# A change to a kernel

A Trainium2 kernel in raw Bass. Each change is traced through the code before it is run; then its result is given, and at the end why.

## The inputs

The reference program's inputs, by name, type and shape:

~~~text
L0_attn_x: float32 [4, 1024, 256]
L0_attn_W_in: float32 [1024, 256]
L0_attn_conv_w: float32 [512, 1, 3]
L0_attn_conv_b: float32 [512]
L0_attn_W_xproj: float32 [96, 512]
L0_attn_W_dt: float32 [512, 64]
L0_attn_b_dt: float32 [512]
L0_attn_A_log: float32 [16]
L0_attn_D: float32 [512]
L0_attn_W_out: float32 [256, 512]
L0_ffn_router_w: float32 [8, 256]
L0_ffn_router_b: float32 [8]
L0_ffn_expert_w: float32 [8, 256, 256]
L0_ffn_expert_b: float32 [8, 256]
L1_attn_wq: float32 [256, 1024]
L1_attn_wk: float32 [256, 1024]
L1_attn_wv: float32 [256, 1024]
L1_attn_wo: float32 [1024, 256]
L1_attn_proj: float32 [64, 64]
L1_attn_w1: float32 [256, 1024]
L1_attn_b1: float32 [1024]
L1_attn_w2: float32 [1024, 256]
L1_attn_b2: float32 [256]
L1_attn_g1: float32 [256]
L1_attn_beta1: float32 [256]
L1_attn_g2: float32 [256]
L1_attn_beta2: float32 [256]
L1_ffn_wqkv: float32 [2, 256, 1536]
L1_ffn_q_scale: float32 [2, 64]
L1_ffn_k_scale: float32 [2, 64]
L1_ffn_wo: float32 [2, 512, 256]
L1_ffn_ln_g: float32 [2, 256]
L1_ffn_ln_b: float32 [2, 256]
L1_ffn_w1: float32 [2, 256, 1364]
L1_ffn_b1: float32 [2, 1364]
L1_ffn_w2: float32 [2, 682, 256]
L1_ffn_b2: float32 [2, 256]
~~~

## The kernel

This version passes the check below. Parts that the changes do not touch are left out, as marked.

~~~python
import concourse.bass as bass
from concourse import mybir
from contextlib import ExitStack
import numpy as np
FP32 = mybir.dt.float32
BF16 = mybir.dt.bfloat16
ALU = mybir.AluOpType
ACT = mybir.ActivationFunctionType
AX = mybir.AxisListType
P = 128
B, L, D = 4, 1024, 256
T = B * L
KD = D // P
BLK = 512
TB = BLK // P
NBLK = T // BLK
NT = T // P
LP = L + 1
EPS = 1e-5
HID, NS, RANK = 512, 16, 64
CT = HID // P
E = 8
H1, DH = 16, 64
FF1 = 1024
H2 = 8
INNER = H2 * DH
HID2 = int(D * 4 * 2 / 3)
MASKED = -1e30
class Turn:
    def __init__(self, pair, side):
        self.pair, self.side = pair, side
        self.i = pair * 2 + side
    def next(self):
        return Turn(self.pair, 1) if self.side == 0 else Turn(self.pair + 1, 0)
    def before(self):
        return Turn(self.pair, 0) if self.side else Turn(self.pair - 1, 1)
# ... lines 37 to 40 left out
    def __init__(self, sem, per=1, credit=0):
        self.sem, self.per, self.credit = sem, per, credit * per
    def at(self, i, k=None):
        return i * self.per + (self.credit + (self.per if k is None else k))
class Transfers:
    def __init__(self, sems, per=1, credit=0):
        self.sems, self.per, self.credit = sems, 16 * per, 16 * per * credit
    def at(self, turn, back=0):
        return turn.pair * self.per + (self.credit + self.per * (1 - back))
    def total(self, pairs):
        return self.credit + self.per * pairs
def give_credit(eng, *counts):
    for c in counts:
        for sem in (c.sems if isinstance(c, Transfers) else [c.sem]):
            eng.sem_inc(sem, c.credit)
class Scope:
    def __init__(self, nc, ctx, tag):
        self.nc, self.ctx, self.tag, self.sems = nc, ctx, tag, []
# ... lines 59 to 64 left out
    def sb(self, name, shape, dt=FP32):
        return self.ctx.enter_context(self.nc.sbuf_tensor(f"{self.tag}_{name}", shape, dt))
    def ps(self, name, shape, dt=FP32):
        return self.ctx.enter_context(self.nc.psum_tensor(f"{self.tag}_{name}", shape, dt))
    def sem(self, name):
        self.sems.append(self.nc.alloc_semaphore(f"{self.tag}_{name}"))
        return self.sems[-1]
    def counter(self, name, per=1, credit=0):
        return Counter(self.sem(name), per, credit)
    def transfer(self, name, per=1, credit=0):
        return Transfers([self.sem(f"{name}{s}") for s in range(2)], per, credit)
# ... lines 76 to 78 left out
        self.loaded, self.total = nc.alloc_semaphore(f"{tag}_loaded"), 0
    def sb(self, name, shape, dt=FP32):
        return self.memory.enter_context(self.nc.sbuf_tensor(f"{self.tag}_{name}", shape, dt))
def tiles_of(rows):
    return rows.rearrange("(t p) d -> p t d", p=P)
def block_rows(stream, turn, shift=0):
# ... lines 85 to 89 left out
        last = nc.vector.bn_stats(sums[:, t, :], x[:, t, :])
# ... lines 91 to 94 left out
        last = nc.vector.bn_aggr(mv[:, t, :], sums[:, t, :])
# ... lines 96 to 103 left out
        last = nc.vector.tensor_scalar(out[:, t, :], x[:, t, :], mv[:, t, 0:1], rstd[:, t:t + 1],
                                       ALU.subtract, ALU.mult)
# ... lines 106 to 109 left out
def state_space_stage(nc, tag, w, src, dst, ident):
# ... lines 111 to 114 left out
    SLOTS = 3
# ... lines 116 to 139 left out
        state = s.sb("state", [P, 2, CT, BLK])
# ... lines 141 to 150 left out
        x_in, after_in = [s.sem(f"x_in{k}") for k in range(SLOTS)], s.sem("after_in")
# ... lines 152 to 157 left out
        tp_ready, hT_ready = s.counter("tp_ready", per=KD), s.counter("hT_ready", per=KD)
# ... lines 159 to 173 left out
        state_ready = s.counter("state_ready", per=CT, credit=2)
# ... lines 175 to 182 left out
        pairs = [low, high]
        FIRST, END = -20, NS * N + 11
        def rows(stream, k):
            return stream[k * BLK:(k + 1) * BLK, :]
# ... lines 187 to 192 left out
            def load(k):
                sp.wait_ge(out_ready.sem, out_ready.at(k - SLOTS))
                sp.dma_start(x[:, k % SLOTS, :, :], tiles_of(rows(src, k))).then_inc(x_in[k % SLOTS], 16)
# ... lines 196 to 755 left out
class MoeWeights(Weights):
    def __init__(self, nc, memory, tag, w):
        super().__init__(nc, memory, tag)
        self.w, self.total = w, 16 * 4
# ... lines 760 to 764 left out
        self.rank = self.sb("rank", [P, E])
    def load(self, sp):
        w = self.w
        sp.dma_start(self.router[:, :, :], w["router"].rearrange("(k p) n -> p k n", p=P)).then_inc(self.loaded, 16)
        sp.dma_start(self.router_b[:, :], w["router_b"].partition_broadcast(P)).then_inc(self.loaded, 16)
        sp.dma_start(self.rank[:, :], w["rank"].partition_broadcast(P)).then_inc(self.loaded, 16)
        sp.dma_start(self.expert_b[:, :], w["expert_b"]).then_inc(self.loaded, 16)
        sp.dma_start(self.experts[:, :, :], w["experts"].rearrange("(k p) n -> p k n", p=P)).then_inc(self.experts_in, 16)
def moe_stage(nc, tag, own, src, dst, ident, upcoming):
    with ExitStack() as ctx:
# ... lines 775 to 777 left out
        experts, router, router_b, expert_b, rank = own.experts, own.router, own.router_b, own.expert_b, own.rank
# ... lines 779 to 784 left out
        best, total, key_max = s.sb("best", [P, TB]), s.sb("total", [P, TB]), s.sb("key_max", [P, TB])
# ... lines 786 to 796 left out
        x_in = s.transfer("x_in")
        sums_ready, mv_ready = s.counter("sums_ready", per=2), s.counter("mv_ready")
        eps_added, rstd_ready, n_ready = s.counter("eps_added"), s.counter("rstd_ready"), s.counter("n_ready")
        tp_ready, hT_ready = s.counter("tp_ready"), s.counter("hT_ready", credit=1)
# ... lines 801 to 807 left out
        y_out = s.transfer("y_out", credit=1)
        block = ctx.enter_context(nc.Block())
        @block.sync
        def _(sp):
            def load(turn):
                sp.dma_start(x[:, turn.side, :, :], flat_rows(src, turn)).then_inc(x_in.sems[turn.side], 16)
# ... lines 814 to 859 left out
        def _(dve):
# ... lines 861 to 906 left out
            def gate_columns(turn):
                dve.wait_ge(gateT_made.sem, gateT_made.at(turn.i))
                nc.vector.tensor_copy(gateT[0:E, turn.side, :], small[0:E, :]).then_inc(gateT_ready.sem, 1)
# ... lines 910 to 920 left out
            dve.wait_ge(own.loaded, own.total)
# ... lines 922 to 927 left out
        def _(pe):
            def transposes(turn):
                pe.wait_ge(n_ready.sem, n_ready.at(turn.i))
                pe.wait_ge(hT_ready.sem, hT_ready.at(turn.i - 1))
# ... lines 932 to 935 left out
            def route(turn):
                pe.wait_ge(hT_ready.sem, hT_ready.at(turn.i))
# ... lines 938 to 948 left out
            def tile(turn, t):
# ... lines 950 to 957 left out
                for pair in range(PAIRS):
                    if t:
                        pe.wait_ge(sum_ready.sem, sum_ready.at(turn.i, (t - 1) * E + 2 * pair + 2))
                    else:
                        pe.wait_ge(sum_ready.sem, sum_ready.at(turn.i - 1, (TB - 1) * E + 2 * pair + 2))
# ... lines 963 to 978 left out
            pe.wait_ge(own.loaded, own.total)
# ... lines 980 to 982 left out
            pe.wait_ge(own.experts_in, 16)
            turns(pe, NBLK, body)
# ... lines 985 to 997 stand in the diff
            sp.dma_start(self.wT[:, j, :, :], w[name].rearrange("(r p) d -> p r d", p=P)).then_inc(self.loaded, 16)
        for j in range(2):
            sp.dma_start(self.proj[j * DH:(j + 1) * DH, :], w["proj"]).then_inc(self.loaded, 16)
# ... lines 1001 to 1034 stand in the diff
        pc = [s.ps(f"pc{k}", [P, 512]) for k in range(3)]
        pt = s.ps("pt", [P, 512])
        score_banks = [pb[0], pb[1], pc[0], pc[1]]
# ... lines 1038 to 1045 stand in the diff
        tp_ready, hT_ready = s.counter("tp_ready"), s.counter("hT_ready", credit=1)
        proj_ready, exp_ready = s.counter("proj_ready", per=6), s.counter("exp_ready", per=4)
        min_ready, phi_ready = s.counter("min_ready", per=4), s.counter("phi_ready", per=4, credit=1)
# ... lines 1049 to 1061 stand in the diff
                at = turn.i * P
# ... lines 1063 to 1089 stand in the diff
            for side in range(2):
                sp.wait_ge(y_out.sems[side], y_out.total(NT // 2))
        @block.gpsimd
        def _(pool):
# ... lines 1094 to 1100 stand in the diff
                i = turn.i
                pool.wait_ge(mv_ready.sem, mv_ready.at(i))
                nc.gpsimd.tensor_tensor(rstd[:, :], mv[:, :, 1], eps[:, :], ALU.add).then_inc(eps_added.sem, 1)
# ... lines 1104 to 1106 left out
                nc.gpsimd.tensor_tensor(rstd2[:, :], mv[:, :, 1], rstd[:, :], ALU.mult).then_inc(eps_added.sem, 1)
                pool.wait_ge(eps_added.sem, eps_added.at(i, 2))
                nc.gpsimd.tensor_tensor(rstd2[:, :], rstd2[:, :], rstd[:, :], ALU.mult).then_inc(eps_added.sem, 1)
                pool.wait_ge(eps_added.sem, eps_added.at(i, 3))
# ... lines 1111 to 1126 stand in the diff
                nc.scalar.activation(wqk[:, j, k, g * 512:(g + 1) * 512], pa[f % 2][:, :], ACT.Copy).then_inc(folded_read.sem, 1)
            def grow(turn):
                for g in range(4):
                    act.wait_ge(proj_ready.sem, proj_ready.at(turn.i, g + 1))
                    act.wait_ge(phi_ready.sem, phi_ready.at(turn.i if g >= 2 else turn.i - 1, g - 1 if g >= 2 else g + 3))
                    nc.scalar.activation(grown[:, g % 2, :], pa[g % 2][:, :], ACT.Exp).then_inc(exp_ready.sem, 1)
            def values(turn, g):
                act.wait_ge(proj_ready.sem, proj_ready.at(turn.i, 5 + g))
                heads = H1 // 2
                nc.scalar.activation(v[:, turn.side, g * heads:(g + 1) * heads, 0:DH],
                                                pa[g][:, :].rearrange("p (h d) -> p h d", d=DH), ACT.Copy).then_inc(v_ready.sem, 1)
            def body(turn, before, more, more2):
# ... lines 1139 to 1158 stand in the diff
            values(Turn(0, 0), 0)
            values(Turn(0, 0), 1)
# ... lines 1161 to 1167 stand in the diff
            def front(turn):
                dve.wait_ge(rstd_ready.sem, rstd_ready.at(turn.i))
                nc.vector.tensor_scalar(h[:, turn.side, :], x[:, turn.side, 0, :], mv[:, 0, 0:1],
                                                   rstd[:, 0:1], ALU.subtract, ALU.mult).then_inc(h_ready.sem, 1)
                dve.wait_ge(h_ready.sem, h_ready.at(turn.i))
                dve.wait_ge(rstd2_ready.sem, rstd2_ready.at(turn.i))
                nc.vector.tensor_scalar(n[:, :], h[:, turn.side, :], rstd2[:, 0:1], None, ALU.mult).then_inc(n_ready.sem, 1)
            def hidden(turn):
                dve.wait_ge(tp_ready.sem, tp_ready.at(turn.i))
                for k in range(KD):
                    last = nc.vector.tensor_scalar(hT[:, k, :], pt[:, k * P:(k + 1) * P], gain[:, k:k + 1],
                                                   offset[:, k:k + 1], ALU.mult, ALU.add)
                last.then_inc(hT_ready.sem, 1)
            def features(turn):
                for g in range(4):
                    dve.wait_ge(exp_ready.sem, exp_ready.at(turn.i, g + 1))
                    nc.vector.tensor_scalar(grown[:, g % 2, :], grown[:, g % 2, :], 1.0, None, ALU.min).then_inc(min_ready.sem, 1)
                    dve.wait_ge(min_ready.sem, min_ready.at(turn.i, g + 1))
                    nc.vector.scalar_tensor_tensor(
# ... lines 1187 to 1192 stand in the diff
                dve.wait_ge(y_out.sems[turn.side], y_out.at(turn, back=1))
                nc.vector.tensor_tensor(y[:, turn.side, :], h_keep[:, :], pt[:, 0:D], ALU.add).then_inc(y_ready.sem, 1)
            def body(turn, before, more, more2):
                i = turn.i
                if before:
                    residual(turn.before())
                if more:
                    hidden(turn.next())
                for g in (2, 3, 0, 1):
                    dve.wait_ge(st_ready.sem, st_ready.at(i, (g + 2) % 4 + 1))
                    nc.vector.tensor_tensor(
# ... lines 1204 to 1234 stand in the diff
            dve.wait_ge(own.loaded, own.total)
            dve.wait_ge(zeroed.sem, zeroed.at(0))
            for j in range(2):
                half = slice(j * DH, (j + 1) * DH)
                last = nc.vector.tensor_copy(proj2[half, half], own.proj[half, :])
            last.then_inc(proj_laid.sem, 1)
            dve.wait_ge(consts.sem, consts.at(0))
            statistics(Turn(0, 0))
# ... lines 1243 to 1248 stand in the diff
            residual(Turn(NT // 2 - 1, 1))
        @block.tensor
        def _(pe):
            pe.wait_ge(own.loaded, own.total)
# ... lines 1253 to 1262 left out
            def transposes(turn):
                pe.wait_ge(n_ready.sem, n_ready.at(turn.i))
                pe.wait_ge(hT_ready.sem, hT_ready.at(turn.i - 1))
                pe.wait_ge(y_ready.sem, y_ready.at(turn.i - 2))
# ... lines 1267 to 1269 left out
            def queries_keys(turn):
                pe.wait_ge(hT_ready.sem, hT_ready.at(turn.i))
                for g in range(4):
                    if g < 2:
                        pe.wait_ge(v_ready.sem, v_ready.at(turn.i - 1, g + 1))
                    else:
                        pe.wait_ge(phi_ready.sem, phi_ready.at(turn.i, g - 1))
                    for r in range(GP):
                        cols = slice((g % 2 * GP + r) * P, (g % 2 * GP + r + 1) * P)
# ... lines 1279 to 1282 left out
            def values(turn, g):
                pe.wait_ge(phi_ready.sem, phi_ready.at(turn.i, 3 + g))
# ... lines 1285 to 1288 left out
            def scores_of(turn, g):
                i, side = turn.i, turn.side
                for j in range(2):
# ... lines 1292 to 1298 stand in the diff
                        ins = nc.tensor.matmul(score_banks[2 * g + j][:, a * P:(a + 1) * P],
                                               qkT[half, side, 1, g * GP + a, :],
                                               qkT[half, side, 0, g * GP + a, :], start=True, stop=True)
                        if a == GP - 1:
                            ins.then_inc(st_ready.sem, 1)
            def body(turn, before, more, more2):
# ... lines 1305 to 1356 stand in the diff
            transposes(Turn(0, 0))
            queries_keys(Turn(0, 0))
# ... lines 1359 to 1361 left out
class FfnWeights(Weights):
# ... lines 1363 to 1365 left out
        self.total = 16 * 6
# ... lines 1367 to 1372 left out
    def load(self, sp):
        w = self.w
        sp.dma_start(self.w1[:, :, :], w["w1"].rearrange("(k p) n -> p k n", p=P)).then_inc(self.loaded, 16)
        sp.dma_start(self.w2[:, :, :], w["w2"].rearrange("(m p) n -> p m n", p=P)).then_inc(self.loaded, 16)
        sp.dma_start(self.b1[:, :, :], w["b1"].rearrange("p (g m) -> p g m", m=self.b1.shape[2])).then_inc(self.loaded, 16)
        sp.dma_start(self.b2[:, :], w["b2"].partition_broadcast(P)).then_inc(self.loaded, 16)
        for v, to in ((w["gain"], self.gain), (w["offset"], self.offset)):
            sp.dma_start(to[:, :], v.rearrange("(k p) -> p k", p=P),
                         allow_slow_non_contiguous=True).then_inc(self.loaded, 16)
def ffn_stage(nc, tag, glu, own, src, shift_src, add_src, out_flat, out_padded, norm_out, ident, upcoming):
# ... lines 1383 to 1386 left out
    with ExitStack() as ctx:
# ... lines 1388 to 1393 left out
        add = s.sb("add", [P, 2, TB, D]) if add_src is not None else None
# ... lines 1395 to 1408 left out
        x_in = s.transfer("x_in", per=1 + 2 * shift_src + (add_src is not None))
# ... lines 1410 to 1413 left out
        hT_ready = s.counter("hT_ready", credit=1)
# ... lines 1415 to 1419 left out
        y_ready = s.counter("y_ready", per=TB, credit=2)
        y_out = s.transfer("y_out", per=(out_flat is not None) + (out_padded is not None and not norm_out), credit=1)
# ... lines 1422 to 1429 left out
        def _(sp):
            def load(turn):
                if shift_src:
                    sp.dma_start(xs[:, turn.side, :, 0:D // 2], block_rows(src, turn)[:, :, 0:D // 2]).then_inc(x_in.sems[turn.side], 16)
                    sp.dma_start(xs[:, turn.side, :, D // 2:D],
                                         block_rows(src, turn, 1)[:, :, D // 2:D]).then_inc(x_in.sems[turn.side], 16)
                    sp.dma_start(x[:, turn.side, :, :], block_rows(src, turn)).then_inc(x_in.sems[turn.side], 16)
                else:
                    sp.dma_start(x[:, turn.side, :, :], flat_rows(src, turn)).then_inc(x_in.sems[turn.side], 16)
                if add_src is not None:
                    sp.dma_start(add[:, turn.side, :, :], flat_rows(add_src, turn)).then_inc(x_in.sems[turn.side], 16)
# ... lines 1441 to 1467 left out
        def _(pool):
# ... lines 1469 to 1475 left out
            def body(turn, more):
# ... lines 1477 to 1481 left out
                first = nc.gpsimd.tensor_tensor(res[:, :, :], x[:, turn.side, :, :], b2_all, ALU.add)
# ... lines 1483 to 1496 left out
        def _(act_eng):
# ... lines 1498 to 1500 left out
            def body(turn, more):
                for m, width in enumerate(widths):
                    if glu:
# ... lines 1504 to 1509 left out
                        bank = up[2 * (m % 2) + (width == P)]
# ... lines 1511 to 1585 left out
        def _(pe):
# ... lines 1587 to 1594 left out
            def body(turn, more):
                pe.wait_ge(hT_ready.sem, hT_ready.at(turn.i))
                for m, width in enumerate(widths):
# ... lines 1598 to 1602 left out
                    for g in range(1 + (glu and width == P)):
                        bank = up[2 * (m % 2) + g] if glu else up[m % 4]
# ... lines 1605 to 1628 left out
class WindowConstants(Weights):
    def __init__(self, nc, memory, tag, w):
        super().__init__(nc, memory, tag)
        self.w, self.total = w, 16
        self.masks = self.sb("masks", [P, 3, 2 * P])
    def load(self, sp):
        w = self.w
        sp.dma_start(self.masks[:, :, :], w["masks"].rearrange("p (a n) -> p a n", n=2 * P)).then_inc(self.loaded, 16)
class WindowWeights(Weights):
    def __init__(self, nc, memory, tag, w, shared, first):
        super().__init__(nc, memory, tag)
        self.w, self.total, self.shared, self.first = w, 16 * 8, shared, first
# ... lines 1641 to 1643 left out
    def load(self, sp):
        w = self.w
        if self.first:
            self.shared.load(sp)
        sp.dma_start(self.wqkv[:, :, :], w["wqkv"].rearrange("(k p) n -> p k n", p=P)).then_inc(self.loaded, 16)
        sp.dma_start(self.wo[:, :, :], w["wo"].rearrange("(r p) n -> p r n", p=P)).then_inc(self.loaded, 16)
        for at, vec in ((0, "q_scale"), (1, "k_scale")):
            sp.dma_start(self.scales[:, at * DH:(at + 1) * DH], w[vec].partition_broadcast(P)).then_inc(self.loaded, 16)
            for j in range(2):
                to = (2 + at) * DH + j * (DH // 2)
                sp.dma_start(self.scales[:, to:to + DH // 2],
                             w[vec][(1 - j) * (DH // 2):(2 - j) * (DH // 2)].partition_broadcast(P))\
                  .then_inc(self.loaded, 16)
def window_attention_stage(nc, tag, own, src, dst, ident, upcoming):
    PR = H2 // 2
    with ExitStack() as ctx:
# ... lines 1660 to 1662 left out
        masks = own.shared.masks
# ... lines 1664 to 1677 left out
        den, rden = s.sb("den", [P, H2]), s.sb("rden", [P, H2])
        probsT = s.sb("probsT", [P, H2, 2, P])
        wide, rden_rows = s.sb("wide", [P, INNER]), s.sb("rden_rows", [P, PR, P])
# ... lines 1681 to 1688 left out
        x_in, res_in = s.transfer("x_in", per=3), s.transfer("res_in")
        table_ready = s.counter("table_ready")
        tp_ready, hT_ready = s.counter("tp_ready"), s.counter("hT_ready", credit=1)
# ... lines 1692 to 1703 left out
        ot_made, rden_ready, oT_ready = s.counter("ot_made"), s.counter("rden_ready"), s.counter("oT_ready", credit=1)
        wide_ready = s.counter("wide_ready")
        spread_made, rows_ready = s.counter("spread_made"), s.counter("rows_ready", credit=1)
        out_ready, y_ready = s.counter("out_ready"), s.counter("y_ready", credit=3)
        y_out = s.transfer("y_out", credit=1)
# ... lines 1709 to 1714 left out
            def load(turn):
                at = row(turn)
                return [(xs[:, turn.side, 0:D // 2], src[bass.ds(at + 1, P), 0:D // 2]),
                        (xs[:, turn.side, D // 2:D], src[bass.ds(at, P), D // 2:D]),
                        (raw[:, turn.side, :], own.w["tables"][bass.ds(turn.i * P, P), :])]
# ... lines 1720 to 1777 left out
        def _(act):
# ... lines 1779 to 1833 left out
            first = Turn(0, 0)
# ... lines 1835 to 1842 left out
        def _(dve):
            give_credit(dve, ss_steps, rot_ready, oT_ready, y_ready, y_out)
            dve.wait_ge(consts.sem, consts.at(0))
            def rotate(turn, j):
# ... lines 1847 to 1849 left out
                half = DH // 2
                def of_table(at, width):
                    return table[:, turn.side, at:at + width].unsqueeze(1).to_broadcast([P, H2, width])
                def heads(a):
# ... lines 1854 to 1929 left out
            first = Turn(0, 0)
# ... lines 1931 to 1940 left out
        def _(pe):
# ... lines 1942 to 1952 left out
            def project(turn, g):
                bank = pa[g % 2]
# ... lines 1955 to 1967 left out
            def scores(turn, g):
# ... lines 1969 to 1977 left out
                for r in range(2):
                    for j in range(2):
                        half = slice(j * DH, (j + 1) * DH)
# ... lines 1981 to 2063 left out
            first = Turn(0, 0)
# ... lines 2065 to 2072 left out
def rotary_tables():
    f = np.float32
    half = np.arange(0, DH, 2, dtype=f)
    inv = (f(1.0) / np.power(f(10000.0), half / f(DH))).astype(f)
    t = np.arange(L, dtype=f)
    freqs = t[:, None] * inv[None, :]
    base = (half + f(0.4 * DH)) / f(1.4 * DH)
    power = (t - f(L // 2)) / f(64.0)
    scale = np.power(base[None, :], power[:, None]).astype(f)
    cos, sin = np.cos(freqs).astype(f), np.sin(freqs).astype(f)
    parts = [cos * scale * f(8), cos / scale, sin * scale * f(8), sin / scale]
    full = [np.concatenate([-a if n >= 2 else a, a], axis=1) for n, a in enumerate(parts)]
    return np.tile(np.concatenate(full, axis=1).astype(f), (B, 1))
def window_masks():
    t, j = np.arange(P)[:, None], np.arange(P)[None, :]
    own, before = np.where(j <= t, 0.0, MASKED), np.where(j >= t, 0.0, MASKED)
    none = np.full((P, P), MASKED)
    return np.concatenate([own, none, own, before, before, own], axis=1).astype(np.float32)
# ... lines 2091 to 2102 left out
def program(nc, a, out):
    def scratch(name, rows):
        return nc.dram_tensor(name, (rows, D), FP32).ap()
# ... lines 2106 to 2108 left out
    with nc.sbuf_tensor("ident", [P, P], FP32) as ident_sb, ExitStack() as memory:
        with nc.semaphore("ident_in") as ident_in, nc.Block() as block:
            @block.sync
            def _(sp):
                sp.dma_start(ident_sb[:, :], a["ident"]).then_inc(ident_in, 16)
                sp.wait_ge(ident_in, 16)
        ident = ident_sb[:, :]
# ... lines 2116 to 2119 left out
        mlp = {k: a["L1_attn_" + v] for k, v in dict(w1="w1", b1="b1", w2="w2", b2="b2", gain="g2", offset="beta2").items()}
        mlp = FfnWeights(nc, memory, "mlp_w", False, mlp)
        shared = WindowConstants(nc, memory, "win_c", {"masks": a["masks"]})
        win = [WindowWeights(nc, memory, f"win{layer}_w",
                             dict({k: a["L1_ffn_" + k][layer] for k in ("wqkv", "wo", "q_scale", "k_scale")},
                                  tables=a["tables"]), shared, layer == 0) for layer in range(2)]
        glu = [FfnWeights(nc, memory, f"glu{layer}_w", True, {k: a["L1_ffn_" + v][layer] for k, v in dict(
            w1="w1", b1="b1", w2="w2", b2="b2", gain="ln_g", offset="ln_b").items()}) for layer in range(2)]
# ... lines 2128 to 2134 stand in the diff
                    experts=a["L0_ffn_expert_w"], expert_b=a["L0_ffn_expert_b"]))
                moe_stage(nc, "moe", moe, x1, x2, ident, lin)
            linear_attention_stage(nc, "lin", lin, x2, xa, ident, mlp)
        ffn_stage(nc, "mlp", False, mlp, xa, False, x2, x3, h3, True, ident, win[0])
        window_attention_stage(nc, "win0", win[0], h3, a0, ident, glu[0])
        ffn_stage(nc, "glu0", True, glu[0], a0, True, None, None, f0, False, ident, win[1])
        window_attention_stage(nc, "win1", win[1], f0, a1, ident, glu[1])
        ffn_stage(nc, "glu1", True, glu[1], a1, True, x3, out, None, False, ident, None)
        nc.clear_and_free_semaphores([shared.loaded])
# ... lines 2144 to 2157 left out
def laid_out(inputs):
    a = {k: np.asarray(v) for k, v in inputs.items()}
    a["L0_attn_x"] = a["L0_attn_x"].reshape(T, D)
    a["L0_attn_conv_w"] = a["L0_attn_conv_w"].reshape(HID, 3)
    for k in ("L0_attn_W_in", "L0_attn_W_xproj", "L0_attn_W_dt", "L0_attn_W_out", "L0_ffn_router_w",
              "L1_attn_wq", "L1_attn_wk"):
        a[k] = a[k].T
    pad = np.zeros((E + P, D), np.float32)
    pad[0:E] = a["L0_ffn_expert_b"]
    a["L0_ffn_expert_b"] = pad[0:P]
# ... lines 2168 to 2177 stand in the diff
    from concourse.bass_utils import run_bass_kernel_spmd
    nc = bacc.Bacc("TRN2", target_bir_lowering=False, num_devices=1)
    arrays = {f"in_{k}": v for k, v in laid_out(inputs).items()}
    aps = {k[3:]: nc.dram_tensor(k, v.shape, mybir.dt.from_np(v.dtype), kind="ExternalInput").ap()
           for k, v in arrays.items()}
    out = nc.dram_tensor("out", (T, D), FP32, kind="ExternalOutput").ap()
# ... lines 2184 to 2186 left out
~~~

## The check

Each version is built for the chip and then run in the instruction-level simulator with its race detector on. The run must end, and the outputs must be finite and agree with the reference within bounds. A version can fail by a data race, a semaphore race, a deadlock, NaN or inf, wrong values, a read of memory that it has not written, or a refusal by the build. The simulator fills memory that was never written with NaN and refuses most reads of bytes that still belong to an earlier tile.

## Change 1, to the kernel above

~~~diff
--- before.py
+++ after.py
@@ -985,13 +985,14 @@
 class LinWeights(Weights):
     def __init__(self, nc, memory, tag, w):
         super().__init__(nc, memory, tag)
-        self.w, self.total = w, 16 * 9
+        self.w, self.total = w, 16 * 10
         self.wT = self.sb("wT", [P, 2, H1 // 2, D])
         self.proj = self.sb("proj", [P, DH])
         self.wv = self.sb("wv", [P, KD, H1 * DH])
         self.wo = self.sb("wo", [P, H1 // 2, D])
         self.gain, self.offset = self.sb("gain", [P, KD]), self.sb("offset", [P, KD])
         self.causal = self.sb("causal", [P, P])
+        self.of_head = self.sb("of_head", [P, H1 // 2, H1])
     def load(self, sp):
         w = self.w
         for j, name in enumerate(("wqT", "wkT")):
@@ -1001,34 +1002,36 @@
         sp.dma_start(self.wv[:, :, :], w["wv"].rearrange("(k p) n -> p k n", p=P)).then_inc(self.loaded, 16)
         sp.dma_start(self.wo[:, :, :], w["wo"].rearrange("(r p) n -> p r n", p=P)).then_inc(self.loaded, 16)
         sp.dma_start(self.causal[:, :], w["causal"]).then_inc(self.loaded, 16)
+        sp.dma_start(self.of_head[:, :, :], w["of_head"].rearrange("p (r h) -> p r h", h=H1)).then_inc(self.loaded, 16)
         for vec, to in ((w["gain"], self.gain), (w["offset"], self.offset)):
             sp.dma_start(to[:, :], vec.rearrange("(k p) -> p k", p=P),
                          allow_slow_non_contiguous=True).then_inc(self.loaded, 16)
 def linear_attention_stage(nc, tag, own, src, dst, ident, upcoming):
     PR = H1 // 2
     GP = 4
-    VW = DH + 1
-    BANKS = [(0, 3), (3, 6), (6, 8)]
     with ExitStack() as ctx:
         s = Scope(nc, ctx, tag)
         s.adopt(own)
         wT, wv, wo, gain, offset, causal = own.wT, own.wv, own.wo, own.gain, own.offset, own.causal
+        of_head = own.of_head
         proj2 = s.sb("proj2", [P, P])
         wqk = s.sb("wqk", [P, 2, KD, H1 * DH])
         minus_half, eps = s.sb("minus_half", [P, 1]), s.sb("eps", [P, 1])
-        x, keep = s.sb("x", [P, 2, 1, D]), s.sb("keep", [P, 2, 1])
+        x = s.sb("x", [P, 2, 1, D])
         sums, mv, rstd, rstd2 = s.sb("sums", [P, 1, 6]), s.sb("mv", [P, 1, 2]), s.sb("rstd", [P, 1]), s.sb("rstd2", [P, 1])
         h, h_keep, n = s.sb("h", [P, 2, D]), s.sb("h_keep", [P, D]), s.sb("n", [P, D])
         hT = s.sb("hT", [P, KD, P])
         qkT = s.sb("qkT", [P, 2, 2, PR, P])
         grown = s.sb("grown", [P, 2, GP * P])
-        v = s.sb("v", [P, 2, H1, VW])
+        v = s.sb("v", [P, 2, H1, DH])
         k_rows = s.sb("k_rows", [P, PR, P])
         scores = s.sb("scores", [P, H1, P])
-        state = s.sb("state", [P, PR, 2 * VW])
-        den = s.sb("den", [P, H1])
-        attn = s.sb("attn", [P, H1, DH])
-        attnT = s.sb("attnT", [P, PR, P])
+        state = s.sb("state", [P, PR, P])
+        ones = s.sb("ones", [P, P])
+        k_sums = s.sb("k_sums", [P, 2, PR, P])
+        den, rden = s.sb("den", [H1, P]), s.sb("rden", [H1, P])
+        rden_rows, attnT, q_k_sums = wT[:, 0, :, 0:P], wT[:, 0, :, P:2 * P], wT[:, 1, :, 0:P]
+        rden_sent = nc.dram_tensor(f"{tag}_rden_sent", (H1, P), FP32).ap()
         y = s.sb("y", [P, 2, D])
         pa = [s.ps(f"pa{k}", [P, 512]) for k in range(2)]
         pb = [s.ps(f"pb{k}", [P, 512]) for k in range(2)]
@@ -1038,8 +1041,7 @@
         zeroed, proj_laid = s.counter("zeroed"), s.counter("proj_laid")
         folded, folded_read = s.counter("folded", per=4 * KD), s.counter("folded_read", per=4 * KD)
         consts = s.counter("consts")
-        x_in, keep_in = s.transfer("x_in"), s.transfer("keep_in")
-        keep_free = s.sem("keep_free")
+        x_in = s.transfer("x_in")
         sums_ready, mv_ready = s.counter("sums_ready", per=2), s.counter("mv_ready")
         eps_added, rstd_ready, rstd2_ready = s.counter("eps_added", per=4), s.counter("rstd_ready"), s.counter("rstd2_ready")
         h_ready, n_ready, kept = s.counter("h_ready"), s.counter("n_ready"), s.counter("kept")
@@ -1049,13 +1051,16 @@
         v_ready = s.counter("v_ready", per=2, credit=1)
         kt_ready, k_rows_ready = s.counter("kt_ready", per=2), s.counter("k_rows_ready", per=2)
         st_ready, scores_ready = s.counter("st_ready", per=4), s.counter("scores_ready", per=4)
-        num_ready, den_steps = s.counter("num_ready", per=3), s.counter("den_steps", per=6)
-        attn_ready = s.counter("attn_ready", per=3)
-        delta_ready, state_ready = s.counter("delta_ready", per=3), s.counter("state_ready", per=3, credit=1)
-        at_ready, attnT_ready = s.counter("at_ready", per=2), s.counter("attnT_ready", per=2, credit=1)
+        sums_made, sums_weighed = s.counter("sums_made", per=2), s.counter("sums_weighed", per=2)
+        den_made, den_kept, rden_ready = s.counter("den_made"), s.counter("den_kept"), s.counter("rden_ready")
+        rden_out, rden_in = s.sem("rden_out"), s.sem("rden_in")
+        num_ready, attn_ready = s.counter("num_ready", per=2), s.counter("attn_ready", per=2, credit=1)
+        delta_ready, state_ready = s.counter("delta_ready"), s.counter("state_ready", credit=1)
         out_ready, y_ready = s.counter("out_ready"), s.counter("y_ready", credit=2)
         y_out = s.transfer("y_out", credit=1)
         block = ctx.enter_context(nc.Block())
+        def kept_on(turn):
+            return 0.0 if (turn.i + 1) % (L // P) == 0 else 1.0
         @block.sync
         def _(sp):
             def rows(stream, turn):
@@ -1063,27 +1068,26 @@
                 return stream[at:at + P, :]
             def load(to, rows_of, turn, sems):
                 sp.dma_start(to, rows_of).then_inc(sems[turn.side], 16)
+            def widen_reciprocals(turn):
+                sp.wait_ge(rden_ready.sem, rden_ready.at(turn.i))
+                sp.dma_start(rden_sent, rden[:, :]).then_inc(rden_out, 16)
+                sp.wait_ge(rden_out, 16 * (turn.i + 1))
+                sp.wait_ge(attn_ready.sem, attn_ready.at(turn.i - 1))
+                for j in range(2):
+                    sp.dma_start(rden_rows[j * DH:(j + 1) * DH, :, :],
+                                 rden_sent[j:H1:2, :].partition_broadcast(DH)).then_inc(rden_in, 16)
             for first in (Turn(0, 0), Turn(0, 1)):
                 load(x[:, first.side, 0, :], rows(src, first), first, x_in.sems)
-                load(keep[:, first.side, :], rows(own.w["keep"], first), first, keep_in.sems)
             upcoming.load(sp)
             def body(turn, before, more, more2):
                 then = Turn(turn.pair + 1, turn.side)
                 if more2:
-                    x_rows, keep_rows = rows(src, then), rows(own.w["keep"], then)
-                if before:
-                    y_rows = rows(dst, turn.before())
-                if more2:
                     sp.wait_ge(h_ready.sem, h_ready.at(turn.i))
-                    load(x[:, turn.side, 0, :], x_rows, then, x_in.sems)
+                    load(x[:, turn.side, 0, :], rows(src, then), then, x_in.sems)
+                widen_reciprocals(turn)
                 if before:
                     sp.wait_ge(y_ready.sem, y_ready.at(turn.i - 1))
-                    sp.dma_start(y_rows, y[:, 1 - turn.side, :]).then_inc(y_out.sems[1 - turn.side], 16)
-                if more2:
-                    sp.wait_ge(k_rows_ready.sem, k_rows_ready.at(turn.i))
-                    sp.wait_ge(state_ready.sem, state_ready.at(turn.i))
-                    sp.sem_inc(keep_free, 1)
-                    load(keep[:, turn.side, :], keep_rows, then, keep_in.sems)
+                    sp.dma_start(rows(dst, turn.before()), y[:, 1 - turn.side, :]).then_inc(y_out.sems[1 - turn.side], 16)
             trailing(sp, body)
             sp.wait_ge(y_ready.sem, y_ready.at(NT - 1))
             sp.dma_start(rows(dst, Turn(NT // 2 - 1, 1)), y[:, 1, :]).then_inc(y_out.sems[1], 16)
@@ -1094,7 +1098,7 @@
             nc.gpsimd.memset(proj2[:, :], 0.0).then_inc(zeroed.sem, 1)
             nc.gpsimd.memset(minus_half[:, :], -0.5)
             nc.gpsimd.memset(state[:, :, :], 0.0)
-            nc.gpsimd.memset(v[:, :, :, DH:VW], 1.0)
+            nc.gpsimd.memset(ones[:, :], 1.0)
             nc.gpsimd.memset(eps[:, :], EPS).then_inc(consts.sem, 1)
             pool.wait_ge(consts.sem, consts.at(0))
             def front(turn):
@@ -1111,16 +1115,26 @@
                 nc.gpsimd.tensor_tensor(rstd2[:, :], rstd2[:, :], eps[:, :], ALU.add).then_inc(eps_added.sem, 1)
                 pool.wait_ge(eps_added.sem, eps_added.at(i, 4))
                 nc.gpsimd.tensor_tensor(rstd2[:, :], rstd2[:, :], minus_half[:, :], ALU.pow).then_inc(rstd2_ready.sem, 1)
+            def weigh_sums(turn):
+                if turn.i:
+                    pool.wait_ge(den_made.sem, den_made.at(turn.i - 1))
+                for g in range(2):
+                    pool.wait_ge(sums_made.sem, sums_made.at(turn.i, g + 1))
+                    pairs = slice(g * GP, (g + 1) * GP)
+                    nc.gpsimd.tensor_tensor(q_k_sums[:, pairs, :], qkT[:, turn.side, 0, pairs, :],
+                                            k_sums[:, turn.side, pairs, :], ALU.mult).then_inc(sums_weighed.sem, 1)
             def body(turn, before, more, more2):
                 if more2:
                     front(Turn(turn.pair + 1, turn.side))
+                if more:
+                    weigh_sums(turn.next())
             front(Turn(0, 0))
+            weigh_sums(Turn(0, 0))
             front(Turn(0, 1))
             trailing(pool, body)
         @block.scalar
         def _(act):
             give_credit(act, v_ready)
-            give_credit(act, attnT_ready)
             for f in range(4 * KD):
                 j, g, k = f // (2 * KD), f // KD % 2, f % KD
                 act.wait_ge(folded.sem, folded.at(0, f + 1))
@@ -1139,20 +1153,15 @@
                 act.wait_ge(h_ready.sem, h_ready.at(turn.i))
                 act.wait_ge(y_ready.sem, y_ready.at(turn.i - 1))
                 nc.scalar.activation(h_keep[:, :], h[:, turn.side, :], ACT.Copy).then_inc(kept.sem, 1)
-                act.wait_ge(keep_in.sems[turn.side], keep_in.at(turn))
                 for g in range(2):
                     act.wait_ge(kt_ready.sem, kt_ready.at(turn.i, g + 1))
                     nc.scalar.activation(
                         k_rows[:, g * GP:(g + 1) * GP, :], pb[g][:, :].rearrange("p (r d) -> p r d", d=P), ACT.Copy,
-                        scale=keep[:, turn.side, :]).then_inc(k_rows_ready.sem, 1)
+                        scale=kept_on(turn)).then_inc(k_rows_ready.sem, 1)
                 if more:
                     grow(turn.next())
+                if more:
                     values(turn.next(), 0)
-                for g in range(2):
-                    act.wait_ge(at_ready.sem, at_ready.at(turn.i, g + 1))
-                    nc.scalar.activation(
-                        attnT[:, g * GP:(g + 1) * GP, :], pb[g][:, :].rearrange("p (r t) -> p r t", t=P), ACT.Copy).then_inc(attnT_ready.sem, 1)
-                if more:
                     values(turn.next(), 1)
             act.wait_ge(consts.sem, consts.at(0))
             grow(Turn(0, 0))
@@ -1161,7 +1170,7 @@
             trailing(act, body)
         @block.vector
         def _(dve):
-            give_credit(dve, hT_ready, phi_ready, state_ready, y_ready, y_out)
+            give_credit(dve, hT_ready, phi_ready, state_ready, attn_ready, y_ready, y_out)
             def statistics(turn):
                 dve.wait_ge(x_in.sems[turn.side], x_in.at(turn))
                 stats_of(nc, dve, x[:, turn.side, :, :], 1, sums, mv, sums_ready, mv_ready, turn.i)
@@ -1187,6 +1196,19 @@
                         qkT[:, turn.side, g // 2, g % 2 * GP:(g % 2 + 1) * GP, :],
                         pa[g % 2][:, :].rearrange("p (r t) -> p r t", t=P), 0.0,
                         grown[:, g % 2, :].rearrange("p (r t) -> p r t", t=P), ALU.max, ALU.add).then_inc(phi_ready.sem, 1)
+            def key_sums(turn):
+                dve.wait_ge(phi_ready.sem, phi_ready.at(turn.i))
+                if turn.i >= 2:
+                    dve.wait_ge(sums_weighed.sem, sums_weighed.at(turn.i - 2))
+                begins = turn.i % (L // P) == 0
+                for g in range(2):
+                    if not begins:
+                        dve.wait_ge(sums_made.sem, sums_made.at(turn.i - 1, g + 1))
+                    for r in range(g * GP, (g + 1) * GP):
+                        last = nc.vector.tensor_tensor_scan(
+                            k_sums[:, turn.side, r, :], ones[:, :], qkT[:, turn.side, 1, r, :],
+                            0.0 if begins else k_sums[:, 1 - turn.side, r, P - 1:P], ALU.mult, ALU.add)
+                    last.then_inc(sums_made.sem, 1)
             def residual(turn):
                 dve.wait_ge(kept.sem, kept.at(turn.i))
                 dve.wait_ge(out_ready.sem, out_ready.at(turn.i))
@@ -1204,31 +1226,31 @@
                         scores[:, g // 2 * 2 * GP + g % 2:(g // 2 + 1) * 2 * GP:2, :],
                         score_banks[g][:, :].rearrange("p (r t) -> p r t", t=P),
                         causal[:, :].unsqueeze(1).to_broadcast([P, GP, P]), ALU.mult).then_inc(scores_ready.sem, 1)
+                dve.wait_ge(den_made.sem, den_made.at(i))
+                nc.vector.tensor_scalar(den[:, :], pc[2][0:H1, 0:P], 1e-6, None, ALU.add).then_inc(den_kept.sem, 1)
+                dve.wait_ge(den_kept.sem, den_kept.at(i))
+                if i:
+                    dve.wait_ge(rden_out, 16 * i)
+                nc.vector.reciprocal(rden[:, :], den[:, :]).then_inc(rden_ready.sem, 1)
                 if more:
                     features(turn.next())
                 if more2:
                     statistics(Turn(turn.pair + 1, turn.side))
-                for c, (lo, hi) in enumerate(BANKS):
-                    heads = 2 * (hi - lo)
-                    bank = pc[c][:, 0:heads * VW].rearrange("p (h e) -> p h e", e=VW)
+                for c in range(2):
                     dve.wait_ge(num_ready.sem, num_ready.at(i, c + 1))
-                    nc.vector.tensor_scalar(den[:, 2 * lo:2 * hi], bank[:, :, DH], 1e-6, None, ALU.add).then_inc(den_steps.sem, 1)
-                    dve.wait_ge(den_steps.sem, den_steps.at(i, 2 * c + 1))
-                    nc.vector.reciprocal(den[:, 2 * lo:2 * hi], den[:, 2 * lo:2 * hi]).then_inc(den_steps.sem, 1)
-                    dve.wait_ge(den_steps.sem, den_steps.at(i, 2 * c + 2))
-                    nc.vector.tensor_tensor(
-                        attn[:, 2 * lo:2 * hi, :], bank[:, :, 0:DH],
-                        den[:, 2 * lo:2 * hi].unsqueeze(2).to_broadcast([P, heads, DH]), ALU.mult).then_inc(attn_ready.sem, 1)
-                dve.wait_ge(keep_in.sems[turn.side], keep_in.at(turn))
-                for c, (lo, hi) in enumerate(BANKS):
-                    dve.wait_ge(delta_ready.sem, delta_ready.at(i, c + 1))
-                    for j in range(2):
-                        half, cols = slice(j * DH, (j + 1) * DH), slice(j * VW, (j + 1) * VW)
-                        bank = pc[c][half, 0:(hi - lo) * 2 * VW].rearrange("p (r e) -> p r e", e=2 * VW)
-                        last = nc.vector.scalar_tensor_tensor(
-                            state[half, lo:hi, cols], state[half, lo:hi, cols], keep[half, turn.side, :],
-                            bank[:, :, cols], ALU.mult, ALU.add)
-                    last.then_inc(state_ready.sem, 1)
+                    dve.wait_ge(rden_in, 32 * (i + 1))
+                    pairs = slice(c * GP, (c + 1) * GP)
+                    nc.vector.tensor_tensor(attnT[:, pairs, :], pc[c][:, :].rearrange("p (r t) -> p r t", t=P),
+                                            rden_rows[:, pairs, :], ALU.mult).then_inc(attn_ready.sem, 1)
+                dve.wait_ge(delta_ready.sem, delta_ready.at(i))
+                for j in range(2):
+                    half = slice(j * DH, (j + 1) * DH)
+                    last = nc.vector.scalar_tensor_tensor(
+                        state[half, :, half], state[half, :, half], kept_on(turn),
+                        pc[2][half, :].rearrange("p (r e) -> p r e", e=DH), ALU.mult, ALU.add)
+                last.then_inc(state_ready.sem, 1)
+                if more:
+                    key_sums(turn.next())
                 if more2:
                     dve.wait_ge(kept.sem, kept.at(i))
                     front(Turn(turn.pair + 1, turn.side))
@@ -1243,6 +1265,7 @@
             front(Turn(0, 0))
             hidden(Turn(0, 0))
             features(Turn(0, 0))
+            key_sums(Turn(0, 0))
             statistics(Turn(0, 1))
             front(Turn(0, 1))
             trailing(dve, body)
@@ -1292,7 +1315,7 @@
                     if g == 0:
                         pe.wait_ge(k_rows_ready.sem, k_rows_ready.at(i, j + 1))
                     else:
-                        pe.wait_ge(state_ready.sem, state_ready.at(i - 1, j + 1))
+                        pe.wait_ge(attn_ready.sem, attn_ready.at(i - 1, j + 1))
                 for a in range(GP):
                     for j in range(2):
                         half = slice(j * DH, (j + 1) * DH)
@@ -1305,52 +1328,47 @@
                 i, side = turn.i, turn.side
                 pe.wait_ge(phi_ready.sem, phi_ready.at(i))
                 for g in range(2):
-                    pe.wait_ge(attnT_ready.sem, attnT_ready.at(i - 1, g + 1))
+                    if i:
+                        pe.wait_ge(scores_ready.sem, scores_ready.at(i - 1, 3 + g))
                     for r in range(GP):
                         last = nc.tensor.transpose(pb[g][:, r * P:(r + 1) * P], qkT[:, side, 1, g * GP + r, :], ident)
                     last.then_inc(kt_ready.sem, 1)
                 scores_of(turn, 1)
+                scores_of(turn, 0)
+                pe.wait_ge(sums_weighed.sem, sums_weighed.at(i))
+                pe.wait_ge(state_ready.sem, state_ready.at(i - 1))
+                for r in range(PR):
+                    last = nc.tensor.matmul(pc[2][0:H1, 0:P], of_head[:, r, :], q_k_sums[:, r, :],
+                                            start=(r == 0), stop=(r == PR - 1))
+                last.then_inc(den_made.sem, 1)
                 if more:
                     transposes(turn.next())
-                scores_of(turn, 0)
-                if more:
                     queries_keys(turn.next())
+                pe.wait_ge(scores_ready.sem, scores_ready.at(i))
                 pe.wait_ge(v_ready.sem, v_ready.at(i))
-                pe.wait_ge(scores_ready.sem, scores_ready.at(i))
-                for c, (lo, hi) in enumerate(BANKS):
-                    pe.wait_ge(state_ready.sem, state_ready.at(i - 1, c + 1))
-                    for r in range(lo, hi):
-                        at = (r - lo) * 2 * VW
-                        nc.tensor.matmul(pc[c][:, at:at + 2 * VW], qkT[:, side, 0, r, :], state[:, r, :],
-                                         start=True, stop=False, skip_group_check=True)
-                        for j in range(2):
-                            last = nc.tensor.matmul(pc[c][:, at + j * VW:at + (j + 1) * VW], scores[:, 2 * r + j, :],
-                                                    v[:, side, 2 * r + j, :], start=False, stop=(j == 1),
-                                                    skip_group_check=True)
-                    last.then_inc(num_ready.sem, 1)
+                for r in range(PR):
+                    nc.tensor.matmul(pc[r // GP][:, r % GP * P:(r % GP + 1) * P], state[:, r, :], qkT[:, side, 0, r, :],
+                                     start=True, stop=False, skip_group_check=True)
+                for r in range(PR):
+                    for j in range(2):
+                        last = nc.tensor.matmul(pc[r // GP][j * DH:(j + 1) * DH, r % GP * P:(r % GP + 1) * P],
+                                                v[:, side, 2 * r + j, :], scores[:, 2 * r + j, :],
+                                                start=False, stop=True, skip_group_check=True)
+                    if r % GP == GP - 1:
+                        last.then_inc(num_ready.sem, 1)
                 pe.wait_ge(k_rows_ready.sem, k_rows_ready.at(i))
-                for c, (lo, hi) in enumerate(BANKS):
-                    pe.wait_ge(attn_ready.sem, attn_ready.at(i, c + 1))
-                    for r in range(lo, hi):
-                        at = (r - lo) * 2 * VW
-                        for j in range(2):
-                            last = nc.tensor.matmul(pc[c][j * DH:(j + 1) * DH, at + j * VW:at + (j + 1) * VW],
-                                                    k_rows[:, r, j * DH:(j + 1) * DH],
-                                                    v[:, side, 2 * r + j, :], start=True, stop=True)
-                    last.then_inc(delta_ready.sem, 1)
+                pe.wait_ge(den_kept.sem, den_kept.at(i))
+                for r in range(PR):
+                    for j in range(2):
+                        last = nc.tensor.matmul(pc[2][j * DH:(j + 1) * DH, r * DH:(r + 1) * DH],
+                                                k_rows[:, r, j * DH:(j + 1) * DH],
+                                                v[:, side, 2 * r + j, :], start=True, stop=True)
+                last.then_inc(delta_ready.sem, 1)
                 if more:
                     values(turn.next(), 0)
-                pe.wait_ge(attn_ready.sem, attn_ready.at(i))
-                for g in range(2):
-                    pe.wait_ge(scores_ready.sem, scores_ready.at(i, 3 + g))
-                    for r in range(GP):
-                        at = 2 * (g * GP + r)
-                        last = nc.tensor.transpose(pb[g][:, r * P:(r + 1) * P], attn[:, at:at + 2, :], ident)
-                    last.then_inc(at_ready.sem, 1)
-                if more:
                     values(turn.next(), 1)
                     pe.wait_ge(hT_ready.sem, hT_ready.at(turn.next().i))
-                pe.wait_ge(attnT_ready.sem, attnT_ready.at(i))
+                pe.wait_ge(attn_ready.sem, attn_ready.at(i))
                 for r in range(PR):
                     last = nc.tensor.matmul(pt[:, 0:D], attnT[:, r, :], wo[:, r, :], start=(r == 0), stop=(r == PR - 1))
                 last.then_inc(out_ready.sem, 1)
@@ -2128,7 +2146,7 @@
         with ExitStack() as lin_memory:
             lin = {k: a["L1_attn_" + v] for k, v in dict(
                 wqT="wq", wkT="wk", wv="wv", wo="wo", proj="proj", gain="g1", offset="beta1").items()}
-            lin = LinWeights(nc, lin_memory, "lin_w", dict(lin, causal=a["causal"], keep=a["keep"]))
+            lin = LinWeights(nc, lin_memory, "lin_w", dict(lin, causal=a["causal"], of_head=a["of_head"]))
             with ExitStack() as moe_memory:
                 moe = MoeWeights(nc, moe_memory, "moe_w", dict(
                     router=a["L0_ffn_router_w"], router_b=a["L0_ffn_router_b"], rank=a["rank"],
@@ -2168,10 +2186,11 @@
     a.update(gated_ffn(a["L1_ffn_w1"], a["L1_ffn_b1"], a["L1_ffn_w2"]))
     a["L1_attn_b1"] = a["L1_attn_b1"].reshape(FF1 // P, P).T
     a["L0_ffn_expert_w"] = a["L0_ffn_expert_w"].transpose(2, 0, 1).reshape(D, E * D)
-    keep = np.ones((NT, P, 1), np.float32)
-    keep[L // P - 1::L // P] = 0
-    a.update(ident=np.eye(P, dtype=np.float32), rank=np.arange(E, 0, -1).astype(np.float32), causal=np.triu(np.ones((P, P), np.float32)),
-             keep=keep.reshape(T, 1), tables=rotary_tables(), masks=window_masks())
+    of_head = np.zeros((P, H1 // 2, H1), np.float32)
+    for h in range(H1):
+        of_head[h % 2 * DH:(h % 2 + 1) * DH, h // 2, h] = 1
+    a.update(of_head=of_head.reshape(P, -1), ident=np.eye(P, dtype=np.float32), rank=np.arange(E, 0, -1).astype(np.float32), causal=np.triu(np.ones((P, P), np.float32)),
+             tables=rotary_tables(), masks=window_masks())
     return {k: np.ascontiguousarray(v) for k, v in a.items()}
 def kernel(**inputs):
     import concourse.bacc as bacc
~~~

### Trace

1. Hunks in order.
   - LinWeights: total goes to 16*10, and `of_head` is added with its DMA.
   - Buffers: `keep`, `attn` and VW go. `v` becomes [P,2,16,64] and `state` [P,8,128]. `ones`, `k_sums`, `rden` and DRAM `rden_sent` are new. `rden_rows`, `attnT` and `q_k_sums` are views of `wT`.
   - Semaphores: sums_made, sums_weighed, den_made, den_kept, rden_ready, rden_out and rden_in are new. num_ready and attn_ready have per=2, delta_ready and state_ready per=1.
   - SP: `widen_reciprocals`.
   - Pool: memset of `ones`, and `weigh_sums`.
   - ACT: constant scale, and the attnT copies are gone.
   - DVE: `key_sums`, den from pc[2], attnT multiply, state update.
   - PE: den matmul in pc[2], transposed numerators in pc[0] and pc[1], deltas in pc[2].
   - Host: `of_head` replaces `keep`.

2. Loads. The DMAs on `loaded` are 2 wT, 2 proj, wv, wo, causal, of_head, gain and offset: 10, matching 16*10. Space: `k_sums` adds 8 KiB and `ones`/`of_head`/den/rden about 2 KiB, while attn and attnT give back 8 KiB. Growth is small and the total cannot be formed.

3. Do the views of `wT` clash with its use in folding? `weigh_sums(0)` writes wT[:,1,:,0:P] after `sums_made`. That follows phi_ready(0), exp, and projection matmuls reading `wqk`, all issued after the PE fold matmuls. Matmuls complete in program order, so the fold reads are over. attnT and rden_rows are written later still. The three views occupy disjoint index ranges.

4. SP round trip, turn 0: waits rden_ready 1, sends, waits rden_out 16, waits attn_ready.at(-1) = -2+2+2 = 2 (the credit), then issues two broadcasts. DVE waits rden_in 32. Can a turn 1 transfer fill that count? Its send needs rden_ready(1), which DVE raises only after its rden_in wait of turn 0. Turn 1 overwrites `rden` after `dve.wait_ge(rden_out, 16 * i)` = 16, and `rden_sent` after both reads landed. rden_rows waits for attn_ready(0) = 4. Each half covers 64 partitions with 8 heads, [64,8,128], and the head of partition half j and pair r is 2r+j. Consistent.

5. Key sums. `key_sums(0)` starts at 0.0. Turn 1 reads k_sums[:,0,r,127] behind sums_made.at(0,g+1). Turn 2 rewrites side 0 after sums_weighed.at(0) = 2. Turn 8 begins a sequence again. `ones` is memset ahead of `consts`, which DVE waits for. `q_k_sums` for turn 1 waits den_made(0) = 1 before being overwritten. Features of turn 2 overwrite qkT side 0 in DVE body 1, after den_made(1), hence after Pool finished weighing turn 0.

6. pc[2]. PE den waits state_ready.at(i-1) = i+1, so the old deltas have been read. The matmul is lhsT [128,16] with rhs [128,128], output [16,128]; legal. The delta matmuls wait den_kept(i). The first delta starts over den's columns, and each delta group is a single matmul, so clearing bits harms nothing there.

7. Is there a cycle? DVE body i waits tp_ready(i+1) in `hidden`, while PE reaches those transposes after scores_of(0) and den. scores_of(0) needs k_rows_ready(i), which needs y_ready(i-1), raised before `hidden`. den needs sums_weighed(i), from key_sums(i) in DVE body i-1 (or the prologue) and Pool front(i+1), whose mv_ready also comes from there. No wait points back to a later DVE instruction. SP loads x before waiting for the reciprocals, so statistics are not blocked.

8. pb and pc reuse. The kt transposes wait scores_ready(i-1, 3+g): DVE goes through banks in order 2,3,0,1, so values 3 and 4 cover pb[0] and pb[1]. scores_of(1) waits attn_ready.at(i-1,j+1) = 2i+j+1, which is the read of pc[j]. The numerators wait all of scores_ready(i). attnT(i) is written after num_ready(i), which follows the projection of i-1 on PE. These are ordered.

9. Numerators. Previously each pair ran start=True and then its two accumulating matmuls before the next pair began. Now one loop issues `nc.tensor.matmul(pc[r // GP][:, r % GP * P:...], state[:, r, :], qkT[...], start=True, stop=False, skip_group_check=True)` for r = 0..7, and only a second loop issues the score matmuls with `start=False`. Does each partial sum survive until its addition?
   The Trainium skill's PSUM page states that a `first_mm` matmul clears the written bits of the whole 2 KiB bank over the written quadrants, not just of its own columns.
   By hand in pc[0]:
   - r=0 sets the bits of columns 0..127.
   - r=1 clears the bank's bits on all four quadrants and sets 128..255.
   - r=2 leaves only 256..383.
   - r=3 leaves only 384..511.
   pc[1] repeats this for r=4..7.

10. Second loop, r=0, j=0: `v` times `scores` into partitions 0..63, columns 0..127, bits clear, so it overwrites and sets them. j=1 does the same on partitions 64..127, other quadrants, so it overwrites as well. r=1 and r=2 behave alike; r=3 alone adds. In pc[1] only r=7 adds. The state term q·state is lost for pairs 0,1,2,4,5,6, which is 12 of 16 heads. `skip_group_check=True` turns off the check aimed at interleaved groups.

11. Size. At turn 0, state is zero and the loss is invisible. At turn 1 the state holds the whole first block, and by turn 7 seven blocks of 128 rows. The denominator still counts all keys through k_sums, so these heads come out far too small, at turn 7 lacking about seven eighths of their mass. kept_on gives 0.0 at i=7, which restarts the sequence, and turn 8 is right again. All numbers stay finite.

12. Remaining places. The state update takes pc[2][half] as [64,8,64] with one PSUM input and a float scalar; legal. The off-diagonal blocks of `state` keep the memset zeros. The wo matmul reads attnT as lhsT [128,128] after attn_ready(i). Pool reads and writes only SBUF. No unordered access was found.

13. Weighing. The dropped state term is certain on every schedule, because PE order alone fixes the clears. Waits, aliases and the DRAM round trip close. The forecast is finite but wrong outputs from the linear attention stage, in seven of every eight blocks.

Verdict before the run: it gives wrong values (chance of passing: 4 in 100).

### Result

The version passed the check.

## Why change 1 passed

A near version failed with a data race:

~~~text
PsumBankConflict: PSUM bank conflict (core 0): PE WRITE(lin_pc2) and the earlier DVE READ(lin_pc2) both use PSUM bank 6, partitions 0-31, and nothing orders them: the earlier instruction is DVE instruction #2484 and engine PE is only synchronized with DVE instructions through #2483.
Prior Instruction I-18470 : DVE TensorScalarPtr wait:S[lin_den_made]>=32 out=[dt.float32@lin_den_set:[[128, 16], [1, 128]]] in=[dt.float32@lin_pc2_set:[[512, 16], [1, 128]], 0.000001] op0=AluOpType.add reverse0=False op1=AluOpType.bypass reverse1=False apply_transpose=False is_tensor_scalar_addr=False is_scalar_tensor_tensor=False is_tensor_tensor_scan=False negate_second_output=False  update:S[lin_den_kept]++1
[cut]
~~~

From that version to this one:

~~~diff
--- before.py
+++ after.py
@@ -1358,4 +1358,5 @@
                         last.then_inc(num_ready.sem, 1)
                 pe.wait_ge(k_rows_ready.sem, k_rows_ready.at(i))
+                pe.wait_ge(den_kept.sem, den_kept.at(i))
                 for r in range(PR):
                     for j in range(2):
~~~

The easiest place to break is PSUM tile `pc[2]` in the last turn. PE writes the denominators there, DVE reads them with `nc.vector.tensor_scalar(den[:, :], pc[2][0:H1, 0:P], ...)`, and PE then writes the deltas into the same bank. `pe.wait_ge(den_kept.sem, den_kept.at(i))` orders that read before the deltas.

The near version lacks this line. Its message names bank 6, `lin_pc2`, and a read that waited for `S[lin_den_made]>=32`. That is turn 31, the last of NT = 32. PE knew DVE only through #2483, and the read is #2484. Likely #2483 is the last masking multiply, covered by `scores_ready.at(i)`.

In earlier turns `queries_keys(turn.next())` waits on `phi_ready`, which `features(turn.next())` raises after the read in DVE's queue. With no next turn that cover is gone. The message decides the case; the PSUM page's rule is to guard by bank and quadrant.

The interleaved numerators also passed. The PSUM page says each `first_mm` clears the whole bank's bits over the written quadrants, which would drop state terms. The pass does not disagree with that, since the outputs need only agree with the reference within bounds. The printed text does not show how the simulator handles it, and a chip was not run.

The trace in hindsight. Steps 9 to 11 carried the wrong forecast. They quoted `start=True, stop=False, skip_group_check=True`, applied the skill page's bank-wide clear, and took it as certain that the check would show lost terms for 12 of 16 heads. That these lost terms would exceed the bounds was assumed. The new code is split into two loops, which shows the interleaving but not whether the lost terms exceed the bounds, so certainty was too much. The page's concern stays open.

Step 6 reached the real risk with "The delta matmuls wait den_kept(i)", but did not ask which turn needs the wait. The `if more:` around `queries_keys(turn.next())` shows that turn 31 has no other cover. Step 13's forecast of wrong outputs falls with that of steps 9 to 11. The counts in steps 2, 4 and 8 hold on recount.

To carry over. When a PSUM bank gains a second use within a turn, check its read-before-rewrite wait in the last turn, where waits under `if more:` vanish. Keep a term lost under a skill page's rule about clearing written bits apart from a forecast that the outputs leave the check's bounds.
